# A change to a kernel

A Trainium2 kernel in Tile. Each change is traced through the code before it is run; then its result is given, and at the end why.

## The inputs

The reference program's inputs, by name, type and shape:

~~~text
x: float32 [2, 1024, 256]
cond_2048: float32 [2, 512]
cond_1024: float32 [2, 256]
mask_BxS_ik0: int32 [2, 1024]
mask_BxS_ff1: float32 [2, 1024]
L0_cond_ln_g: float32 [256]
L0_cond_ln_b: float32 [256]
L0_cond_ada_w: float32 [768, 512]
L0_cond_ada_b: float32 [768]
L0_cond_in_proj_w: float32 [1024, 256]
L0_cond_conv_w: float32 [512, 4]
L0_cond_conv_b: float32 [512]
L0_cond_x_proj_w: float32 [96, 512]
L0_cond_dt_proj_w: float32 [512, 64]
L0_cond_dt_proj_b: float32 [512]
L0_cond_A_log: float32 [512, 16]
L0_cond_D_param: float32 [512]
L0_cond_out_proj_w: float32 [256, 512]
L1_cond_norm1_g: float32 [256]
L1_cond_norm1_b: float32 [256]
L1_cond_norm2_g: float32 [256]
L1_cond_norm2_b: float32 [256]
L1_cond_Wx: float32 [512, 256]
L1_cond_bx: float32 [512]
L1_cond_Wz: float32 [512, 256]
L1_cond_bz: float32 [512]
L1_cond_Wf: float32 [256, 512]
L1_cond_bf: float32 [256]
L1_cond_Wada: float32 [768, 512]
L1_cond_bada: float32 [768]
L1_cond_Wc1: float32 [512, 512]
L1_cond_bc1: float32 [512]
L1_cond_Wc2: float32 [512, 512]
L1_cond_bc2: float32 [512]
L1_cond_Wdbc1: float32 [96, 512]
L1_cond_Wdt1: float32 [512, 64]
L1_cond_bdt1: float32 [512]
L1_cond_Alog1: float32 [512, 16]
L1_cond_Dp1: float32 [512]
L1_cond_Wdbc2: float32 [96, 512]
L1_cond_Wdt2: float32 [512, 64]
L1_cond_bdt2: float32 [512]
L1_cond_Alog2: float32 [512, 16]
L1_cond_Dp2: float32 [512]
L2_cond_norm_scale: float32 [256]
L2_cond_norm_bias: float32 [256]
L2_cond_Wq: float32 [256, 256]
L2_cond_bq: float32 [256]
L2_cond_Wk: float32 [256, 256]
L2_cond_bk: float32 [256]
L2_cond_Wv: float32 [256, 256]
L2_cond_bv: float32 [256]
L2_cond_film_emb_W: float32 [512, 512]
L2_cond_film_emb_b: float32 [512]
L2_cond_film_norm_scale: float32 [256]
L2_cond_film_norm_bias: float32 [256]
L2_cond_film_out_W: float32 [256, 256]
L2_cond_film_out_b: float32 [256]
L3_cond_norm_w: float32 [256]
L3_cond_norm_b: float32 [256]
L3_cond_q_w: float32 [256, 256]
L3_cond_q_b: float32 [256]
L3_cond_k_w: float32 [256, 256]
L3_cond_k_b: float32 [256]
L3_cond_v_w: float32 [256, 256]
L3_cond_v_b: float32 [256]
L3_cond_emb_w: float32 [512, 512]
L3_cond_emb_b: float32 [512]
L3_cond_sb_norm_w: float32 [256]
L3_cond_sb_norm_b: float32 [256]
L3_cond_out_w: float32 [256, 256]
L3_cond_out_b: float32 [256]
~~~

## The kernel

This version passes the check below. Parts that the changes do not touch are left out, as marked.

~~~python
from contextlib import ExitStack
import concourse.bass as bass
import concourse.tile as tile
from concourse import mybir
from concourse._compat import with_exitstack
from concourse.bass import ts
from concourse.bass_utils import run_bass_kernel_spmd
from concourse.masks import make_identity
F32 = mybir.dt.float32
I32 = mybir.dt.int32
AF = mybir.ActivationFunctionType
ALU = mybir.AluOpType
AX = mybir.AxisListType
B, T, D, DI, N, R = 2, 1024, 256, 512, 16, 64
H, DH = 16, 16
P = 128
NT = T // P
NS, DS = 4, 32
# ... lines 19 to 25 stand in the diff
    ("ln_g0", 2), ("ln_b0", 2), ("ada_b0", 4), ("conv_w", 16), ("conv_b", 4),
    ("dt_b0", 4), ("D0", 4), ("Alog0", 64),
    ("n2g", 2), ("n2b", 2), ("bx", 4), ("bz", 4), ("bc1", 4), ("bc2", 4),
    ("dt_b1", 4), ("dt_b2", 4), ("D1", 4), ("D2", 4), ("Alog1", 64), ("Alog2", 64),
    ("ng2", 2), ("nb2", 2), ("bk2", 2), ("emb_b2", 4), ("fg2", 2), ("fb2", 2),
    ("ng3", 2), ("nb3", 2), ("bq3", 4), ("bk3", 4), ("emb_b3", 4), ("fg3", 2), ("fb3", 2),
    ("mask3", 16),
):
    _COLS[_name] = (_NCOLS, _n)
    _NCOLS += _n
_ROWS = {n: i for i, n in enumerate(("bf1", "bq2", "bv2", "bo2", "bv3", "bo3"))}
@with_exitstack
def kernel_body(ctx: ExitStack, tc: tile.TileContext, a: dict, out: bass.AP):
# ... lines 39 to 58 stand in the diff
        return dram.tile(list(shape), F32, tag=name, name=name)
    work = [0]
    def mm(o, w, x, **kw):
        work[0] += x.shape[-1]
        nc.tensor.matmul(o, w, x, **kw)
    def flip(o, x):
        work[0] += P // 2
        nc.tensor.transpose(o, x, ident)
    cols = const.tile([P, _NCOLS], F32, tag="cols", name="cols")
    nc.sync.dma_start(cols, a["cols"])
    cT = const.tile([P, 4, B], F32, tag="cT", name="cT")
    nc.sync.dma_start(cT, a["condT"])
    mcol_i = const.tile([P, B * NT], I32, tag="mcol_i", name="mcol_i")
    nc.sync.dma_start(mcol_i, a["mask_i_cols"])
    ident = const.tile([P, P], F32, tag="ident", name="ident")
    make_identity(nc, ident)
# ... lines 75 to 80 left out
    blk = const.tile([P, P], F32, tag="blk", name="blk")
    nc.gpsimd.memset(blk, 1.0)
    blk3 = blk.rearrange("p (j i) -> p j i", i=DH)
    nc.gpsimd.affine_select(
        out=blk3, in_=blk3, compare_op=ALU.is_ge, fill=0.0, base=0,
        pattern=[[-DH, 8], [0, DH]], channel_multiplier=1,
# ... lines 87 to 91 left out
    sel = const.tile([1, P], F32, tag="sel", name="sel")
# ... lines 93 to 98 left out
    def col(name, i=0, n=1):
        at, size = _COLS[name]
        assert i + n <= size
        return cols[:, at + i : at + i + n]
    def row(name):
        t = small.tile([1, D], F32, tag="row", name="row", bufs=1)
        nc.sync.dma_start(t, a["rows"][:, ts(_ROWS[name], D)])
        return t
# ... lines 107 to 112 left out
    sc = const.tile([P, 4, B], F32, tag="sc", name="sc")
    nc.scalar.activation(sc, cT, AF.Silu)
    def small_t(shape, tag, bufs=2):
        return small.tile(list(shape), F32, tag=tag, name=tag, bufs=bufs)
    def load_k(name, width):
        tiles = []
# ... lines 119 to 125 left out
        ps = bank()
# ... lines 127 to 139 left out
        ps = bank()
# ... lines 141 to 162 left out
    def cond_first():
        w = load_k("ada_w0", 2 * D)
        cond["aff0"] = affine(cond_cols(w, "ada_b0", 4), 2, 0, "ln_g0", "ln_b0", "aff0")
        def gates():
            scb = spread_cond()
            brow, w = abuf((1, D)), abuf((P, 4, D))
# ... lines 169 to 174 left out
            for b in range(B):
                cond["gate0"].append(
# ... lines 177 to 180 left out
    def cond_later():
        scb = spread_cond()
        brow = abuf((1, 3 * D))
        nc.sync.dma_start(brow, a["ada_row1"])
        w = load_k("ada_w1", 3 * D)
        g1 = abuf((P, 2, D))
        nc.sync.dma_start(g1[:, 0, :], a["norm1_g"].partition_broadcast(P))
        nc.sync.dma_start(g1[:, 1, :], a["norm1_b"].partition_broadcast(P))
        yield
        for b in range(B):
            o = cond_rows(w, scb, brow, 0, b, f"shift1_{b}")
            yield
# ... lines 193 to 199 stand in the diff
            nc.gpsimd.tensor_tensor(s, s, g1[:, 0, :], ALU.mult)
            cond["s1"].append(s)
            cond["o1"].append(o)
            yield
        for i in (2, 3):
            w = load_k(f"emb_w{i}", 2 * D)
            cond[f"aff{i}"] = affine(
# ... lines 207 to 215 stand in the diff
        nc.sync.dma_start(t, a[name])
        return t
    def positions(src, i):
        return src[ts(i, 512), :].rearrange("(t p) d -> p t d", p=P)
    def pipe(*pairs):
        last = None
# ... lines 222 to 227 stand in the diff
        yield
    def stats(src):
        mv = small_t((P, 4, 2), "mv", 4)
        for j in range(4):
            st = small_t((P, 6), "st", 4)
            nc.vector.bn_stats(st, src[:, j, :])
            nc.vector.bn_aggr(mv[:, j, :], st)
        return mv
    def root(mv):
        r = small_t((P, 4), "rstd", 4)
        nc.scalar.activation(r, mv[:, :, 1], AF.Ln, bias=eps)
        nc.scalar.activation(r, r, AF.Exp, scale=-0.5)
        return r
    def refine(mv, r):
        q = small_t((P, 4), "newt", 4)
        nc.vector.scalar_tensor_tensor(q, mv[:, :, 1], EPS, r, ALU.add, ALU.mult)
        nc.vector.tensor_tensor(q, q, r, ALU.mult)
        nc.vector.tensor_scalar(q, q, -0.5, 1.5, ALU.mult, ALU.add)
        nc.vector.tensor_tensor(r, r, q, ALU.mult)
        nc.vector.scalar_tensor_tensor(q, mv[:, :, 0], -1.0, r, ALU.mult, ALU.mult)
        return q
    def scaled(src, r, q):
        o = abuf((P, 4, D))
        for j in range(4):
            nc.scalar.activation(
                o[:, j, :], src[:, j, :], AF.Identity,
                bias=q[:, j : j + 1], scale=r[:, j : j + 1],
            )
        return o
    def normed(src, res):
        mvs = []
        for t in src:
            mvs.append(stats(t))
            yield
        rs = [root(mv) for mv in mvs]
        yield
        qs = [refine(mv, r) for mv, r in zip(mvs, rs)]
        yield
# ... lines 266 to 285 stand in the diff
        for k in range(n):
            mm(
                ps, w[:, k, wat + m * P : wat + (m + 1) * P], src[k][:, ts(ch, 512)],
# ... lines 289 to 297 stand in the diff
                res.append(abuf())
            kw = {} if bias is None else {"bias": bias(m)}
            nc.scalar.activation(res[-1][:, ts(ch, 512)], ps, AF.Identity, **kw)
        def leave(m):
            if func is AF.Silu:
                silu(res[-1])
            if to is not None:
                nc.sync.dma_start(to[ts(m, P), :], res[-1])
            if not keep:
                res.pop()
            if count is not None:
                count.append(m)
        ps = project(w, wat, src, 0, 0)
        yield
        for m in range(4):
            take(m, 0, ps)
            ps = project(w, wat, src, m, 1)
            yield
            take(m, 1, ps)
            if m < 3:
                ps = project(w, wat, src, m + 1, 0)
            if func is AF.Silu:
# ... lines 320 to 322 left out
    def by_position(w, src, t2, bias=None):
        ps = bank().rearrange("p (t d) -> p t d", t=2)
        n = len(src)
        for i in range(2):
            for k in range(n):
                mm(
                    ps[:, i, :], src[k][:, ts(2 * t2 + i, P)], w[:, k, :],
                    start=(k == 0), stop=(bias is None and k == n - 1),
                )
            if bias is not None:
                mm(ps[:, i, :], ones, bias, start=False, stop=True)
# ... lines 334 to 347 stand in the diff
        return t
    def ssm_inputs(key, u, w_xp, w_dt, dt_b, st):
        dbl = abuf((R + 2 * N, T))
        def low(ch):
            ps = bank()
            for k in range(4):
                mm(
                    ps[: R + 2 * N, :], w_xp[:, k, :], u[k][:, ts(ch, 512)],
# ... lines 356 to 358 left out
        def take(ch, ps):
            nc.scalar.copy(dbl[:, ts(ch, 512)], ps[: R + 2 * N, :])
        yield from pipe(*(
            (lambda ch=ch: low(ch), lambda ps, ch=ch: take(ch, ps)) for ch in range(2)
        ))
        st["bc"] = dbuf((2 * N, T), f"bc_{key}")
        nc.sync.dma_start(st["bc"], dbl[R : R + 2 * N, :])
        st["dt"] = dbuf((2, DI, T), f"dt_{key}")
        def high(d, ch):
            ps = bank()
            mm(ps, w_dt[:, ts(d, P)], dbl[:R, ts(ch, 512)], start=True, stop=True)
            return ps
        def parts(d, ch, ps, dt, dtu):
            nc.scalar.activation(dt[:, ts(ch, 512)], ps, AF.Abs, bias=col(dt_b, d))
            nc.scalar.activation(dtu[:, ts(ch, 512)], ps, AF.Relu, bias=col(dt_b, d))
        ps = high(0, 0)
        yield
        for d in range(4):
            dt, dtu = abuf(), abuf()
# ... lines 378 to 392 left out
    def layer0(b, st):
# ... lines 394 to 400 left out
        xn = [abuf() for _ in range(2)]
# ... lines 402 to 436 left out
    def layer1(b, x0, st1, st2):
        mz = []
        xn = []
# ... lines 440 to 448 left out
        def first():
            while not written[b]:
                yield 2 * T
            xt = [abuf((P, 4, D)) for _ in range(2)]
            for i in range(2):
                nc.sync.dma_start(xt[i], positions(x0, i))
            w_xz = weight("xz_w", 2, 2 * DI)
            st1["x"] = dbuf((T, D), f"x1{b}")
            yield 2 * T
            skip = []
            yield from normed(xt, skip)
            for v in skip:
                nc.vector.tensor_tensor(v, v, twice(cond["s1"][b], 4), ALU.mult)
                nc.gpsimd.tensor_tensor(v, v, twice(cond["o1"][b], 4), ALU.add)
                yield
            o = []
            yield from normed(skip, o)
            for i, v in enumerate(skip):
                nc.gpsimd.tensor_tensor(v, v, twice(cond["gate1"][b], 4), ALU.mult)
                nc.gpsimd.tensor_tensor(xt[i], xt[i], v, ALU.add)
                nc.sync.dma_start(positions(st1["x"], i), xt[i])
                yield
            xn.extend(abuf() for _ in range(2))
            yield from channels(
                o, xn, AF.Identity, lambda c: col("n2g", c), lambda c: col("n2b", c)
            )
            yield from projected(
                w_xz, DI, xn, AF.Identity, lambda m: col("bz", m), mz
            )
            st2["g"] = dbuf((DI, T), f"g1{b}")
            yield from projected(
                w_xz, 0, xn, AF.Silu, lambda m: col("bx", m), [], False, st2["g"], st2["gates"]
# ... lines 481 to 487 stand in the diff
            xr = small_t((P, 2, D), "xr")
            nc.sync.dma_start(xr, part(src, t2))
# ... lines 490 to 501 stand in the diff
    class Behind:
        def __init__(self):
            self.queue = []
            self.credit = 0
        def add(self, *steps):
            self.queue.extend(steps)
        def first(self, steps):
            self.queue.insert(0, steps)
        def step(self):
            while self.queue:
# ... lines 512 to 518 stand in the diff
        def slot(self, columns):
# ... lines 520 to 525 stand in the diff
                self.step()
    behind = Behind()
    class Scan:
        def __init__(self, key, nA, Dp, rev, gate, add=None):
            self.st = {"key": key, "have": [], "gates": []}
            self.nA, self.Dp, self.rev, self.gate, self.add = nA, Dp, rev, gate, add
            self.bc = [[None] * NK, [None] * NK]
            self.sp, self.ys, self.rest, self.res = {}, {}, {}, []
        def load_bc(self, k):
            for w in range(2):
                t = bcp.tile([P, T], F32, tag="bc", name="bc")
                at = w * N + k * NS
                nc.sync.dma_start(
                    t,
                    self.st["bc"][at : at + NS, :].unsqueeze(0).to_broadcast([DS, NS, T]),
                )
                self.bc[w][k] = t
        def load_spread(self, c, w):
            behind.until(lambda: len(self.st["have"]) > c // 4)
            t = spread.tile([P, T], F32, tag=f"sp{w}", name=f"sp{w}")
            nc.sync.dma_start(
                t,
                self.st["dt"][w, c * DS : (c + 1) * DS, :]
                .unsqueeze(1).to_broadcast([DS, NS, T]),
            )
            self.sp[c, w] = t
        def load_rest(self, d):
            srcs = {"u": self.st["u"]}
            if self.add is not None:
                srcs["y"] = self.add.st["y"]
# ... lines 556 to 566 left out
        def decay(self, c, k):
            dA = wide("dA")
            at = c * NK + k
# ... lines 570 to 575 left out
        def tile(self, c, k, dA, e):
            far = k % 2 == 1 and c % 2 == 0
            h = e if far else dA
            if self.rev:
                nc.vector.tensor_tensor_scan(
                    h[:, ::-1], dA[:, ::-1], e[:, ::-1], 0.0, ALU.mult, ALU.add
                )
            else:
                nc.vector.tensor_tensor_scan(h, dA, e, 0.0, ALU.mult, ALU.add)
            eng = nc.gpsimd if far else nc.vector
            eng.tensor_tensor(e, h, self.bc[1][k], ALU.mult)
# ... lines 587 to 599 left out
        def fold(self, d, cp, k, es):
            for ch in range(2):
                for j, e in enumerate(es):
                    at = (2 * cp + j) * DS
# ... lines 604 to 607 left out
        def finish(self, d):
            t = yp.tile([P, T], F32, tag="y", name="y")
            if self.gate:
                nc.vector.tensor_tensor(t, self.ys[d], self.rest[d]["g"], ALU.mult)
                self.res.append(t)
            else:
                if d == 0:
                    self.st["y"] = dbuf((DI, T), f"y_{self.st['key']}")
                nc.scalar.copy(t, self.ys[d])
                nc.sync.dma_start(self.st["y"][ts(d, P), :], t)
    def chain(scans, rates, after):
# ... lines 619 to 622 left out
        made = {"decay": {}, "inputs": {}}
        def ahead(n, kind):
# ... lines 625 to 632 left out
        def following(p):
            q = p - pairs[p][3] + NK
            if q < len(pairs):
                i, d, cp, _ = pairs[q]
# ... lines 637 to 650 left out
        for p, (i, d, cp, k) in enumerate(pairs):
# ... lines 652 to 662 left out
            ahead(2 * p + 2, "inputs")
            if k == 2 and nxt:
                nxt[0].load_spread(nxt[1] + 1, 1)
            ahead(2 * p + 1, "decay")
            if p:
                fold(p - 1)
            first = cp == 0 and k == 0
            ended = first and p and ((i, d - 1) if d else (i - 1, 3))
            if ended and not scans[ended[0]].gate:
                scans[ended[0]].finish(ended[1])
            behind.slot(rates[i])
            s.tile(4 * d + 2 * cp, k, made["decay"].pop(2 * p), made["inputs"][2 * p])
            if ended:
                if scans[ended[0]].gate:
                    scans[ended[0]].finish(ended[1])
# ... lines 678 to 681 left out
            ahead(2 * p + 2, "decay")
            if k == 2 and nxt:
                nxt[0].load_spread(nxt[1] + 1, 0)
            ahead(2 * p + 3, "inputs")
            behind.slot(rates[i])
            s.tile(4 * d + 2 * cp + 1, k, made["decay"].pop(2 * p + 1), made["inputs"][2 * p + 1])
            if final and i + 1 < len(scans):
                scans[i + 1].load_bc(k)
# ... lines 690 to 798 stand in the diff
                rq[:, ts(t2, 2), :].rearrange("p t h -> p (t h)").unsqueeze(2)
# ... lines 800 to 908 stand in the diff
        s20 = Scan("20", negA[2], "D2", True, True, s10)
        s11 = Scan("11", negA[1], "D1", False, False)
        s21 = Scan("21", negA[2], "D2", True, True, s11)
        p00, p01 = layer0(0, s00.st), layer0(1, s01.st)
        p10, p20 = layer1(0, x0[0], s10.st, s20.st)
        p11, p21 = layer1(1, x0[1], s11.st, s21.st)
        later = cond_later()
        def out0(b, y):
            yield from residual(
                y, weight("out_w0", 4, D), None, cond["gate0"][b], a["x"][b], x0[b]
            )
            written[b] = True
        def out1(b, x1, y):
            yield from residual(
                y, weight("f_w", 4, D), row("bf1"), cond["gate1"][b], x1, x2[b]
            )
        behind.add(p00)
# ... lines 926 to 931 stand in the diff
            [
                lambda: behind.first(out0(0, s00.res)),
# ... lines 934 to 958 stand in the diff
    def cols(v):
        return v.reshape(-1, P).T
    def cols2(v):
        return v.reshape(-1, P, v.shape[1]).transpose(1, 0, 2).reshape(P, -1)
    def states(v):
        o = v.reshape(DI // DS, DS, NK, NS).transpose(1, 3, 0, 2)
        return o.reshape(P, -1)
    def heads(v, const_at=None):
        o = np.zeros((*v.shape[:-1], H, 32), v.dtype)
        o[..., :DH] = v.reshape(*v.shape[:-1], H, DH)
        if const_at is not None:
            o[..., const_at] = 1.0
        return o.reshape(*v.shape[:-1], H * 32)
    by_name = {
# ... lines 973 to 983 left out
        "ng2": cols(f["L2_cond_norm_scale"]), "nb2": cols(f["L2_cond_norm_bias"]),
        "bk2": cols(f["L2_cond_bk"]), "emb_b2": cols(f["L2_cond_film_emb_b"]),
        "fg2": cols(f["L2_cond_film_norm_scale"]), "fb2": cols(f["L2_cond_film_norm_bias"]),
        "ng3": cols(f["L3_cond_norm_w"]), "nb3": cols(f["L3_cond_norm_b"]),
        "bq3": cols(heads(f["L3_cond_q_b"], 17)), "bk3": cols(heads(f["L3_cond_k_b"], 16)),
# ... lines 989 to 1035 left out
~~~

## The check

Each version is built for the chip and then run in the instruction-level simulator with its race detector on. The run must end, and the outputs must be finite and agree with the reference within bounds. A version can fail by a data race, a semaphore race, a deadlock, NaN or inf, wrong values, a read of memory that it has not written, or a refusal by the build. The simulator fills memory that was never written with NaN and refuses most reads of bytes that still belong to an earlier tile. Tile gives a tile its slot at its first write; tiles of one tag take their slots in the order in which the code first writes them, while other ready work may be reordered; a deadlock over slots is found when the kernel is built.

## Change 1, to the kernel above

~~~diff
--- before.py
+++ after.py
@@ -19,7 +19,8 @@
 NK = N // NS
 EPS = 1e-5
 NEG = -1e30
-RATES = (1350, 1250, 700, 950, 760, 800)
+RATES = (1350, 1250, 700, 950, 800, 1400)
+RATES3 = (520, 400)
 _COLS = {}
 _NCOLS = 0
 for _name, _n in (
@@ -39,20 +40,22 @@
     nc = tc.nc
     const = ctx.enter_context(tc.tile_pool(name="const", bufs=1))
     wp = ctx.enter_context(tc.tile_pool(name="wp", bufs=1))
-    act = ctx.enter_context(tc.tile_pool(name="act", bufs=13))
+    act = ctx.enter_context(tc.tile_pool(name="act", bufs=14))
     hbp = ctx.enter_context(tc.tile_pool(name="hbp", bufs=6))
     small = ctx.enter_context(tc.tile_pool(name="small", bufs=2))
     dram = ctx.enter_context(tc.tile_pool(name="dram", bufs=1, space=bass.MemoryType.DRAM))
-    psC = ctx.enter_context(tc.tile_pool(name="psC", bufs=2, space=bass.MemoryType.PSUM))
     home = [act]
-    def abuf(shape=(P, T), dtype=F32):
-        return home[0].tile(list(shape), dtype, tag="act", name="act_t")
-    wides = []
-    def wide(tag="wide"):
-        bufs = {"dA": 2, "ys": 1, "wide": 3}[tag]
-        return wides[-1].tile([P, T], F32, tag=tag, name=f"{tag}_t", bufs=bufs)
-    def bank():
-        return psC.tile([P, 512], F32, tag="bank", name="bank_t")
+    def abuf(shape=(P, T), dtype=F32, pool=None):
+        return (pool or home[0]).tile(list(shape), dtype, tag="act", name="act_t")
+    psum = []
+    def wide(tag):
+        bufs = {"dA": 2, "ys": 1}[tag]
+        return psum[-1].tile([P, T], F32, tag=tag, name=f"{tag}_t", bufs=bufs)
+    def bank(tag=None):
+        tag = tag or mode["bank"]
+        return psum[-1].tile([P, 512], F32, tag=tag, name=f"{tag}_t", bufs=banks[tag])
+    banks = {"bank": 2, "av": 1, "sc": 6}
+    mode = {"bank": "bank", "part": False, "least": 640}
     def hb():
         return hbp.tile([P, T], F32, tag="hb", name="hb_t")
     def dbuf(shape, name):
@@ -193,7 +196,7 @@
             s = cond_rows(w, scb, brow, D, b, f"scale1_{b}")
             yield
             cond["gate1"].append(cond_rows(w, scb, brow, 2 * D, b, f"gate1_{b}"))
-            t = small_t((P, D), "t")
+            t = small_t((P, 2, D), "t2", 1)[:, 0, :]
             nc.gpsimd.tensor_scalar(s, s, 1.0, None, ALU.add)
             nc.gpsimd.tensor_tensor(t, s, g1[:, 1, :], ALU.mult)
             nc.gpsimd.tensor_tensor(o, o, t, ALU.add)
@@ -207,9 +210,11 @@
                 cond_cols(w, f"emb_b{i}", 4), 0, 2, f"fg{i}", f"fb{i}", f"aff{i}"
             )
             yield
-    def weight(name, k, width):
+    def weight(name, k, width, at=0):
         t = wp.tile([P, k, width], F32, tag=f"w{k * width}", name=f"w_{name}")
-        nc.sync.dma_start(t, a[name].rearrange("(k p) m -> p k m", p=P))
+        nc.sync.dma_start(
+            t, a[name].rearrange("(k p) m -> p k m", p=P)[:, :, at : at + width]
+        )
         return t
     def weight64(name):
         t = wp.tile([R, DI], F32, tag="dt", name=f"w_{name}")
@@ -222,6 +227,8 @@
         for make, use in pairs:
             if last is not None:
                 last[0](last[1])
+                if mode["part"]:
+                    yield
             last = (use, make())
             yield
         last[0](last[1])
@@ -266,20 +273,28 @@
         for t, r, q in zip(src, rs, qs):
             res.append(scaled(t, r, q))
             yield
-    def channels(src, dst, func, scale, bias):
+    def silu(t):
+        nc.scalar.activation(t, t, AF.Silu)
+        nc.scalar.preload_act_table_set("natural_log_exp_and_others")
+    def channels(src, dst, func, scale, bias, halves=(0, 1)):
         def turn(i, c):
             ps = bank()
             for j in range(4):
-                flip(ps[:, ts(j, P)], src[i][:, j, ts(c, P)])
+                flip(ps[:, ts(j, P)], src[halves.index(i)][:, j, ts(c, P)])
             return ps
         def take(i, c, ps):
             nc.scalar.activation(
-                dst[c][:, ts(i, 512)], ps, func, bias=bias(c), scale=scale(c)
-            )
-        return pipe(*(
+                dst[c][:, ts(i, 512)], ps, AF.Identity, bias=bias(c), scale=scale(c)
+            )
+        yield from pipe(*(
             (lambda i=i, c=c: turn(i, c), lambda ps, i=i, c=c: take(i, c, ps))
-            for i in range(2) for c in range(2)
+            for i in halves for c in range(2)
         ))
+        if func is AF.Silu:
+            done = slice(512 * halves[0], 512 * halves[-1] + 512)
+            nc.scalar.activation(dst[0][:, done], dst[0][:, done], func)
+            silu(dst[1][:, done])
+            yield
     def project(w, wat, src, m, ch):
         ps = bank()
         n = len(src)
@@ -289,9 +304,6 @@
                 start=(k == 0), stop=(k == n - 1),
             )
         return ps
-    def silu(t):
-        nc.scalar.activation(t, t, AF.Silu)
-        nc.scalar.preload_act_table_set("natural_log_exp_and_others")
     def projected(w, wat, src, func, bias, res, keep=True, to=None, count=None):
         def take(m, ch, ps):
             if ch == 0:
@@ -334,14 +346,6 @@
         return ps
     def twice(v, n=2):
         return v.unsqueeze(1).to_broadcast([P, n, D])
-    def heads4(w, src):
-        pair = [wide() for _ in range(2)]
-        for j in range(4):
-            r = slice(32 * j, 32 * j + 32)
-            nc.tensor.matmul(
-                pair[j // 2][:, ts(j % 2, 512)], w(r), src(r), start=True, stop=True
-            )
-        return pair
     def diag(v, name):
         t = small_t((P, P), name, 1 if name != "dgD" else 2)
         nc.gpsimd.tensor_scalar(t, ident, v, None, ALU.mult)
@@ -481,7 +485,7 @@
             )
             yield from one_way(1, st1)
         return first(), one_way(2, st2)
-    def residual(y, w, bias, gate, src, dst):
+    def residual(y, w, bias, gate, src, dst, t2s=range(NT // 2)):
         def part(v, t2):
             return v[ts(t2, 2 * P), :].rearrange("(t p) d -> p t d", p=P)
         def make(t2):
@@ -490,12 +494,15 @@
             return xr, by_position(w, y, t2, bias)
         def use(t2, v):
             xr, ps = v
-            t = small_t((P, 2, D), "t2")
-            nc.vector.tensor_tensor(t, ps, twice(gate), ALU.mult)
-            nc.gpsimd.tensor_tensor(xr, xr, t, ALU.add)
+            if gate is None:
+                nc.vector.tensor_tensor(xr, xr, ps, ALU.add)
+            else:
+                t = small_t((P, 2, D), "t2", 1)
+                nc.vector.tensor_tensor(t, ps, twice(gate), ALU.mult)
+                nc.gpsimd.tensor_tensor(xr, xr, t, ALU.add)
             nc.sync.dma_start(part(dst, t2), xr)
         return pipe(*(
-            (lambda t2=t2: make(t2), lambda v, t2=t2: use(t2, v)) for t2 in range(NT // 2)
+            (lambda t2=t2: make(t2), lambda v, t2=t2: use(t2, v)) for t2 in t2s
         ))
     x0 = [dbuf((T, D), f"x0{b}") for b in range(B)]
     written = [False] * B
@@ -512,7 +519,7 @@
                 at = work[0]
                 try:
                     least = next(self.queue[0])
-                    return max(work[0] - at, least or 640)
+                    return max(work[0] - at, least or mode["least"])
                 except StopIteration:
                     self.queue.pop(0)
             return 0
@@ -520,6 +527,9 @@
             self.credit = min(self.credit + columns, 2 * T)
             while self.queue and self.credit > 0:
                 self.credit -= self.step()
+        def finish(self, steps):
+            while any(steps is q for q in self.queue):
+                self.step()
         def until(self, done):
             while not done():
                 assert self.queue
@@ -690,109 +700,133 @@
         fold(len(pairs) - 1)
         scans[-1].finish(3)
         after[-1]()
-    def run(steps):
-        for _ in steps:
-            pass
-    def stylize(b, xb, y, aff, w_o, bias, last):
+    def stylize(b, y, aff, w_o, bias, src, dst, halves=(0, 1)):
         s, o = cond[aff]
+        yn = []
+        yield from normed(y, yn)
+        y.clear()
         hT = [abuf() for _ in range(2)]
-        yn = []
-        run(normed(y, yn))
-        run(channels(
-            yn, hT, AF.Silu, lambda c: s[:, c, b : b + 1], lambda c: o[:, c, b : b + 1]
-        ))
-        for t2 in range(NT // 2):
-            ps = by_position(w_o, hT, t2, bias)
-            xs = xb[t2 // 2][:, ts(t2 % 2, 2), :]
-            nc.vector.tensor_tensor(xs, xs, ps, ALU.add)
-            if last:
-                nc.sync.dma_start(
-                    out[b, ts(t2, 2 * P), :].rearrange("(t p) d -> p t d", p=P), xs
-                )
-    def normed_channels(xb, g, bias):
-        xn = [abuf() for _ in range(2)]
+        yield from channels(
+            yn, hT, AF.Silu, lambda c: s[:, c, b : b + 1], lambda c: o[:, c, b : b + 1], halves
+        )
+        yield from residual(
+            hT, w_o, bias, None, src, dst, range(2 * halves[0], 2 * halves[-1] + 2)
+        )
+    def normed_channels(src, g, bias, xn):
+        xb = [abuf((P, 4, D)) for _ in range(2)]
+        for i in range(2):
+            nc.sync.dma_start(xb[i], positions(src, i))
+        yield 2 * T
         o = []
-        run(normed(xb, o))
-        run(channels(o, xn, AF.Identity, lambda c: col(g, c), lambda c: col(bias, c)))
-        return xn
-    def layer2(b, xb, w2):
-        xn = normed_channels(xb, "ng2", "nb2")
-        mneg_i = abuf((P, T), I32)
+        yield from normed(xb, o)
+        xn.extend(abuf() for _ in range(2))
+        yield from channels(o, xn, AF.Identity, lambda c: col(g, c), lambda c: col(bias, c))
+    def layer2(b, src, dst):
+        w2 = weight("w2", 2, 4 * D)
+        xn = []
+        yield from normed_channels(src, "ng2", "nb2", xn)
+        mneg_i, mneg = abuf((P, T), I32), abuf()
         nc.sync.dma_start(mneg_i, a["mask_i"][b].partition_broadcast(P))
-        mneg = abuf()
+        yield 2 * T
         nc.vector.tensor_scalar(mneg, mneg_i, 1.0, NEG, ALU.is_equal, ALU.mult)
         kp = [abuf((P, 4, D)) for _ in range(2)]
         for c in range(2):
             kT = abuf()
-            for ch in range(2):
+            def masked(ch, ps):
                 nc.vector.scalar_tensor_tensor(
-                    kT[:, ts(ch, 512)], project(w2, D, xn, c, ch), col("bk2", c),
-                    mneg[:, ts(ch, 512)], ALU.add, ALU.add,
-                )
-            mx = small.tile([P, 1], F32, tag="kmx", name="kmx")
+                    kT[:, ts(ch, 512)], ps, col("bk2", c), mneg[:, ts(ch, 512)],
+                    ALU.add, ALU.add,
+                )
+            yield from pipe(*(
+                (lambda ch=ch: project(w2, D, xn, c, ch), lambda ps, ch=ch: masked(ch, ps))
+                for ch in range(2)
+            ))
+            mx = small_t((P, 1), "kmx")
             nc.vector.tensor_reduce(mx, kT, AX.X, ALU.max, negate=True)
-            sm = small.tile([P, 1], F32, tag="ksm", name="ksm")
+            yield
+            sm = small_t((P, 1), "ksm")
             nc.scalar.activation(kT, kT, AF.Exp, bias=mx, accum_out=sm)
+            yield
             nc.vector.reciprocal(sm, sm)
             nc.vector.tensor_scalar(kT, kT, sm, None, ALU.mult)
-            for i in range(2):
+            yield
+            def turned(i):
                 ps = bank()
                 for j in range(4):
-                    nc.tensor.transpose(ps[:, ts(j, P)], kT[:, ts(4 * i + j, P)], ident)
-                nc.scalar.copy(
-                    kp[i][:, :, ts(c, P)], ps.rearrange("p (t d) -> p t d", t=4)
-                )
+                    flip(ps[:, ts(j, P)], kT[:, ts(4 * i + j, P)])
+                return ps
+            def put(i, ps):
+                nc.scalar.copy(kp[i][:, :, ts(c, P)], ps.rearrange("p (t d) -> p t d", t=4))
+            yield from pipe(*(
+                (lambda i=i: turned(i), lambda ps, i=i: put(i, ps)) for i in range(2)
+            ))
         r_bv2 = row("bv2")
         vp = [abuf((P, 4, D)) for _ in range(2)]
-        for t2 in range(NT // 2):
-            ps = by_position(w2[:, :, 2 * D : 3 * D], xn, t2, r_bv2)
+        def kept(t2, ps):
             for i in range(2):
                 t = 2 * t2 + i
                 nc.vector.tensor_scalar(
                     vp[t // 4][:, t % 4, :], ps[:, i, :],
                     keep[:, b * NT + t : b * NT + t + 1], None, ALU.mult,
                 )
+        yield from pipe(*(
+            (lambda t2=t2: by_position(w2[:, :, 2 * D : 3 * D], xn, t2, r_bv2),
+             lambda ps, t2=t2: kept(t2, ps))
+            for t2 in range(NT // 2)
+        ))
         r_bq2 = row("bq2")
         qT = [abuf() for _ in range(2)]
-        rq = small.tile([P, NT, H], F32, tag="rq", name="rq")
+        rq = small.tile([P, NT, H], F32, tag="rq", name="rq", bufs=1)
         for t2 in range(NT // 2):
             ps = by_position(w2[:, :, 0:D], xn, t2, r_bq2)
+            yield
             pv = ps.rearrange("p t (h e) -> p (t h) e", e=DH)
-            mx = small.tile([P, 2 * H], F32, tag="qmx", name="qmx")
+            mx = small_t((P, 2 * H), "qmx")
             nc.vector.tensor_reduce(mx, pv, AX.X, ALU.max)
-            q = small.tile([P, 2, D], F32, tag="t2", name="t2")
+            q = small_t((P, 2, D), "t2", 1)
             qv = q.rearrange("p t (h e) -> p (t h) e", e=DH)
             nc.vector.tensor_tensor(
                 qv, pv, mx.unsqueeze(2).to_broadcast([P, 2 * H, DH]), ALU.subtract
             )
+            yield
             nc.scalar.activation(q, q, AF.Exp)
+            yield
+            ps = bank()
+            for c in range(2):
+                for i in range(2):
+                    flip(ps[:, ts(2 * c + i, P)], q[:, i, ts(c, P)])
             rv = rq[:, ts(t2, 2), :].rearrange("p t h -> p (t h)")
             nc.vector.tensor_reduce(rv, qv, AX.X, ALU.add)
             nc.vector.reciprocal(rv, rv)
-            ps = bank()
-            for c in range(2):
-                for i in range(2):
-                    nc.tensor.transpose(ps[:, ts(2 * c + i, P)], q[:, i, ts(c, P)], ident)
+            yield
             for c in range(2):
                 nc.scalar.copy(qT[c][:, ts(t2, 256)], ps[:, ts(c, 256)])
-        at = small.tile([P, 2, P], F32, tag="at", name="at")
-        for c in range(2):
+            yield
+        at = small.tile([P, 2, P], F32, tag="at", name="at", bufs=1)
+        def inner(c):
             ps = bank()
             for t in range(NT):
-                nc.tensor.matmul(
+                mm(
                     ps[:, :P], vp[t // 4][:, t % 4, ts(c, P)], kp[t // 4][:, t % 4, ts(c, P)],
                     start=(t == 0), stop=(t == NT - 1),
                 )
-            nc.vector.tensor_tensor(at[:, c, :], ps[:, :P], blk, ALU.mult)
+            return ps
+        yield from pipe(*(
+            (lambda c=c: inner(c),
+             lambda ps, c=c: nc.vector.tensor_tensor(at[:, c, :], ps[:, :P], blk, ALU.mult))
+            for c in range(2)
+        ))
         y = [abuf((P, 4, D)) for _ in range(2)]
-        for t2 in range(NT // 2):
+        def outer(t2):
             ps = bank()
             for i in range(2):
                 for c in range(2):
-                    nc.tensor.matmul(
+                    mm(
                         ps[:, ts(2 * i + c, P)], qT[c][:, ts(2 * t2 + i, P)], at[:, c, :],
                         start=True, stop=True,
                     )
+            return ps
+        def divided(t2, ps):
             nc.vector.tensor_tensor(
                 y[t2 // 2][:, ts(t2 % 2, 2), :].rearrange("p t (h e) -> p (t h) e", e=DH),
                 ps.rearrange("p (h e) -> p h e", e=DH),
@@ -800,109 +834,194 @@
                 .to_broadcast([P, 2 * H, DH]),
                 ALU.mult,
             )
-        stylize(b, xb, y, "aff2", w2[:, :, 3 * D :], row("bo2"), False)
-    def layer3(b, xb, w_qk, w_vo):
-        xn = normed_channels(xb, "ng3", "nb3")
+        yield from pipe(*(
+            (lambda t2=t2: outer(t2), lambda ps, t2=t2: divided(t2, ps))
+            for t2 in range(NT // 2)
+        ))
+        yield from stylize(b, y, "aff2", w2[:, :, 3 * D :], row("bo2"), src, dst)
+    def layer3(b, src, st):
+        xn = []
+        w_qk, w_v = weight("qk_w3", 2, 2 * DI), weight("vo_w3", 2, D)
+        yield from normed_channels(src, "ng3", "nb3", xn)
         mrow = abuf((1, T))
         nc.sync.dma_start(mrow, a["mask_f"][b : b + 1, :])
-        nc.vector.tensor_scalar(mrow, mrow, 1.0, 1e6, ALU.subtract, ALU.mult)
         r_bv3 = row("bv3")
-        va = []
-        for t2 in range(NT // 2):
+        def masked(t2, ps):
             v = abuf((P, 2, H, 32))
             nc.gpsimd.memset(v, 0.0)
             nc.gpsimd.memset(v[:, :, :, DH : DH + 1], 1.0)
-            ps = by_position(w_vo[:, :, 0:D], xn, t2, r_bv3)
             for i in range(2):
                 nc.vector.tensor_scalar(
                     v[:, i, :, 0:DH], ps[:, i, :].rearrange("p (h e) -> p h e", e=DH),
                     col("mask3", b * NT + 2 * t2 + i), None, ALU.mult,
                 )
-            va.append(v)
-        ya = []
+            st["v"].append(v)
+        yield from pipe(*(
+            (lambda t2=t2: by_position(w_v, xn, t2, r_bv3),
+             lambda ps, t2=t2: masked(t2, ps))
+            for t2 in range(NT // 2)
+        ))
+        nc.vector.tensor_scalar(mrow, mrow, 1.0, 1e6, ALU.subtract, ALU.mult)
+        def keys(g, ch):
+            ps = bank()
+            for k in range(2):
+                mm(
+                    ps, w_qk[:, k, 512 + g * P : 512 + (g + 1) * P], xn[k][:, ts(ch, 512)],
+                    start=(k == 0), stop=False,
+                )
+            mm(ps, sel, mrow[:, ts(ch, 512)], start=False, stop=True)
+            return ps
         for g in range(4):
-            qa, ka = abuf(), abuf()
-            for ch in range(2):
-                nc.scalar.activation(
-                    qa[:, ts(ch, 512)], project(w_qk, 0, xn, g, ch), AF.Identity,
-                    bias=col("bq3", g),
-                )
-                ps = bank()
-                for k in range(2):
-                    nc.tensor.matmul(
-                        ps, w_qk[:, k, 512 + g * P : 512 + (g + 1) * P], xn[k][:, ts(ch, 512)],
-                        start=(k == 0), stop=False,
-                    )
-                nc.tensor.matmul(ps, sel, mrow[:, ts(ch, 512)], start=False, stop=True)
-                nc.scalar.activation(
-                    ka[:, ts(ch, 512)], ps, AF.Identity, bias=col("bk3", g)
-                )
-            mx = abuf((P, NT, P))
-            nc.gpsimd.memset(mx, 0.0)
-            mh = small.tile([P, NT, 2, 4], F32, tag="mh", name="mh")
-            for t in range(NT):
-                for ch in range(2):
-                    pair = heads4(lambda r: qa[r, ts(t, P)], lambda r: ka[r, ts(ch, 512)])
-                    for i in range(2):
-                        nc.vector.tensor_reduce(
-                            mh[:, t, ch, ts(i, 2)],
-                            pair[i].rearrange("p (j k) -> p j k", j=2), AX.X, ALU.max,
-                        )
-            nc.vector.tensor_tensor(
-                mx.rearrange("p t (j i) -> p t j i", i=32)[:, :, :, DH],
-                mh[:, :, 0, :], mh[:, :, 1, :], ALU.max,
-            )
-            for ch in range(2):
-                ps = bank()
-                for t in range(4):
-                    nc.tensor.transpose(ps[:, ts(t, P)], mx[:, 4 * ch + t, :], ident)
-                nc.vector.tensor_tensor(
-                    qa[:, ts(ch, 512)], qa[:, ts(ch, 512)], ps, ALU.subtract
-                )
-            def scores(step):
-                ch, t = divmod(step, NT)
-                return heads4(lambda r: ka[r, ts(t, P)], lambda r: qa[r, ts(ch, 512)])
-            yg = abuf()
-            ahead = scores(0)
-            for step in range(2 * NT):
-                ch, t = divmod(step, NT)
-                if t == 0:
-                    av = bank()
-                es = [hb() for _ in range(2)]
-                for e, ps in zip(es, ahead):
-                    nc.scalar.activation(e, ps, AF.Exp)
-                if step + 1 < 2 * NT:
-                    ahead = scores(step + 1)
-                for j in range(4):
-                    nc.tensor.matmul(
-                        av[32 * j : 32 * j + 32, :],
-                        va[t // 2][:, t % 2, 4 * g + j, :], es[j // 2][:, ts(j % 2, 512)],
-                        start=(t == 0), stop=(t == NT - 1),
-                    )
-                if t == NT - 1:
-                    nc.vector.tensor_copy(yg[:, ts(ch, 512)], av)
-            ya.append(yg)
-        y = [abuf((P, 4, D)) for _ in range(2)]
-        for t in range(NT):
+            qa, ka = [abuf(pool=act if b else None) for _ in range(2)]
+            def put(o, ch, bias, ps):
+                nc.scalar.activation(o[:, ts(ch, 512)], ps, AF.Identity, bias=bias)
+            yield from pipe(
+                *((lambda ch=ch: project(w_qk, 0, xn, g, ch),
+                   lambda ps, ch=ch: put(qa, ch, col("bq3", g), ps)) for ch in range(2)),
+                *((lambda ch=ch: keys(g, ch),
+                   lambda ps, ch=ch: put(ka, ch, col("bk3", g), ps)) for ch in range(2)),
+            )
+            st["qk"].append((qa, ka))
+            yield
+    def last(b, st, src, i):
+        w_o = weight("vo_w3", 2, D, D)
+        y = [abuf((P, 4, D))]
+        def turn(t):
             ps = bank()
             for g in range(4):
-                nc.tensor.transpose(ps[:, ts(g, P)], ya[g][:, ts(t, P)], ident)
+                flip(ps[:, ts(g, P)], st["y"][g][:, ts(t, P)])
+            return ps
+        def divide(t, ps):
             pv = ps.rearrange("p (h e) -> p h e", e=32)
-            rs = small.tile([P, H, 1], F32, tag="rs", name="rs")
+            rs = small_t((P, H, 1), "rs")
             nc.vector.reciprocal(rs, pv[:, :, DH : DH + 1])
             nc.vector.tensor_tensor(
-                y[t // 4][:, t % 4, :].rearrange("p (h e) -> p h e", e=DH),
+                y[0][:, t % 4, :].rearrange("p (h e) -> p h e", e=DH),
                 pv[:, :, 0:DH], rs.to_broadcast([P, H, DH]), ALU.mult,
             )
-        stylize(b, xb, y, "aff3", w_vo[:, :, D:], row("bo3"), True)
+        yield from pipe(*(
+            (lambda t=t: turn(t), lambda ps, t=t: divide(t, ps))
+            for t in range(4 * i, 4 * i + 4)
+        ))
+        yield from stylize(b, y, "aff3", w_o, row("bo3"), src, out[b], (i,))
+    def attention(sts, done):
+        groups = [(b, g) for b in range(B) for g in range(4)]
+        mx, mh = {}, {}
+        def qk(n):
+            b, g = groups[n]
+            behind.until(lambda: len(sts[b]["qk"]) > g)
+            return sts[b]["qk"][g]
+        def score(n, step, j, top):
+            qa, ka = qk(n)
+            r = slice(32 * j, 32 * j + 32)
+            at, wide_at = divmod(step, 2) if top else divmod(step, NT)[::-1]
+            w, x = (qa, ka) if top else (ka, qa)
+            ps = bank("sc")
+            nc.tensor.matmul(
+                ps, w[r, ts(at, P)], x[r, ts(wide_at, 512)], start=True, stop=True
+            )
+            return ps
+        def top(n, step, j, ps):
+            t, ch = divmod(step, 2)
+            if n not in mh:
+                mh[n] = small.tile([P, NT, 2, 4], F32, tag="mh", name="mh", bufs=2)
+            nc.vector.tensor_reduce(mh[n][:, t, ch, j : j + 1], ps, AX.X, ALU.max)
+        def maxima(n, half):
+            h = slice(4 * half, 4 * half + 4)
+            nc.vector.tensor_tensor(
+                tops.rearrange("p t (j i) -> p t j i", i=32)[:, :, :, DH],
+                mh[n][:, h, 0, :], mh[n][:, h, 1, :], ALU.max,
+            )
+            yield
+            ps = bank("sc")
+            for t in range(4):
+                flip(ps[:, ts(t, P)], tops[:, t, :])
+            yield
+            qa = qk(n)[0]
+            nc.vector.tensor_tensor(
+                qa[:, ts(half, 512)], qa[:, ts(half, 512)], ps, ALU.subtract
+            )
+            yield
+        tops = abuf((P, 4, P))
+        nc.gpsimd.memset(tops, 0.0)
+        def sums(n, step, es):
+            b, g = groups[n]
+            ch, t = divmod(step, NT)
+            if t == 0:
+                sums.av = bank("av")
+            for j in range(4):
+                nc.tensor.matmul(
+                    sums.av[32 * j : 32 * j + 32, :],
+                    sts[b]["v"][t // 2][:, t % 2, 4 * g + j, :], es[j // 2][:, ts(j % 2, 512)],
+                    start=(t == 0), stop=(t == NT - 1),
+                )
+            if t == NT - 1:
+                if ch == 0:
+                    sts[b]["y"].append(abuf())
+                nc.vector.tensor_copy(sts[b]["y"][-1][:, ts(ch, 512)], sums.av)
+        late = None
+        half1 = None
+        for n in range(-1, len(groups)):
+            has_e, has_m = n >= 0, n + 1 < len(groups)
+            rate = RATES3[max(n, 0) // 4]
+            half0 = None
+            for step in range(2 * NT):
+                if half1 is not None:
+                    next(half1)
+                if step == 9 and has_m:
+                    half0 = maxima(n + 1, 0)
+                if half0 is not None and step < 12:
+                    next(half0)
+                es = [hb() for _ in range(2)] if has_e else None
+                for part in range(2):
+                    e = [2 * part, 2 * part + 1]
+                    m = [2 - 2 * part, 3 - 2 * part]
+                    if not has_m:
+                        e, m = (range(4), []) if part == 0 else ([], [])
+                    if not has_e:
+                        e, m = ([], range(4)) if part == 0 else ([], [])
+                    made = []
+                    for i in range(4):
+                        for js, kind in ((e, False), (m, True)):
+                            if i < len(js):
+                                ps = score(n + 1 if kind else n, step, js[i], kind)
+                                made.append((kind, js[i], ps))
+                    for kind, j, ps in made:
+                        if kind:
+                            top(n + 1, step, j, ps)
+                        else:
+                            nc.scalar.activation(
+                                es[j // 2][:, ts(j % 2, 512)], ps, AF.Exp
+                            )
+                    if part == 0 and late is not None:
+                        sums(*late)
+                        if late[0] % 4 == 3 and late[1] == NT - 1:
+                            done(late[0] // 4, 0)
+                        late = None
+                    behind.slot(rate)
+                if has_e:
+                    late = (n, step, es)
+                if step == 2:
+                    half1 = None
+            if has_m:
+                half1 = maxima(n + 1, 1)
+            if n in (3, 7):
+                sums(*late)
+                late = None
+                done(n // 4, 1)
+        mode.update(bank="sc", part=False)
+        while behind.queue:
+            behind.step()
     x2 = [dbuf((T, D), f"x2{b}") for b in range(B)]
+    x3 = [dbuf((T, D), f"x3{b}") for b in range(B)]
+    ctx.enter_context(tc.manual_schedule())
+    sts = [{"v": [], "qk": [], "y": []} for _ in range(B)]
     with ExitStack() as s:
-        s.enter_context(tc.manual_schedule())
         bcp, spread, fin, yp = [
             s.enter_context(tc.tile_pool(name=n, bufs=k))
             for n, k in (("bcp", 8), ("spread", 3), ("fin", 1), ("yp", 4))
         ]
-        wides.append(s.enter_context(tc.tile_pool(name="psS", bufs=1, space=bass.MemoryType.PSUM)))
+        psum.append(s.enter_context(tc.tile_pool(name="psS", bufs=1, space=bass.MemoryType.PSUM)))
         s00 = Scan("00", negA[0], "D0", False, True)
         s01 = Scan("01", negA[0], "D0", False, True)
         s10 = Scan("10", negA[1], "D1", False, False)
@@ -926,6 +1045,7 @@
         for _ in range(7):
             behind.step()
         behind.add(cond_first(), p01, later, p10, p20, p11, p21)
+        front = [layer2(0, x2[0], x3[0]), layer3(0, x3[0], sts[0])]
         chain(
             [s00, s01, s10, s20, s11, s21],
             RATES,
@@ -934,25 +1054,22 @@
                 lambda: behind.first(out0(1, s01.res)),
                 lambda: None,
                 lambda: behind.first(out1(0, s10.st["x"], s20.res)),
+                lambda: behind.add(*front),
                 lambda: None,
-                lambda: behind.first(out1(1, s11.st["x"], s21.res)),
             ],
         )
-        while behind.queue:
-            behind.step()
+        behind.until(lambda: len(sts[0]["qk"]) == 3)
+        steps = out1(1, s11.st["x"], s21.res)
+        behind.first(steps)
+        behind.finish(steps)
     home[0] = ctx.enter_context(tc.tile_pool(name="act2", bufs=20))
-    wides.append(ctx.enter_context(tc.tile_pool(name="psA", bufs=3, space=bass.MemoryType.PSUM)))
-    w2 = weight("w2", 2, 4 * D)
-    xb = []
-    for b in range(B):
-        xb.append([abuf((P, 4, D)) for _ in range(2)])
-        for i in range(2):
-            nc.sync.dma_start(xb[b][i], positions(x2[b], i))
-        layer2(b, xb[b], w2)
-    w_qk = weight("qk_w3", 2, 2 * DI)
-    w_vo = weight("vo_w3", 2, 2 * D)
-    for b in range(B):
-        layer3(b, xb[b], w_qk, w_vo)
+    psum.append(ctx.enter_context(tc.tile_pool(name="psA", bufs=1, space=bass.MemoryType.PSUM)))
+    banks["bank"] = 1
+    mode.update(part=True, least=320)
+    def done(b, half):
+        behind.add(last(b, sts[b], x3[b], half))
+    behind.add(layer2(1, x2[1], x3[1]), layer3(1, x3[1], sts[1]))
+    attention(sts, done)
 def _layout(i):
     import numpy as np
     f = {k: np.asarray(v) for k, v in i.items()}
~~~

### Trace

**Step 1. The hunks.**
- `RATES` changes its last entries, and `RATES3 = (520, 400)` is new.
- `act` goes from 13 to 14 slots. `psC` goes away. `bank()` takes tags `bank` 2 (later 1), `av` 1 and `sc` 6 in `psum[-1]`.
- `t` in `cond_later` becomes a slice of tag `t2`, bufs 1.
- `weight` gains `at`. `pipe` gains an extra yield under `mode["part"]`.
- `silu` moves up. `channels` becomes a generator with `halves`.
- `residual` gains `gate is None` and `t2s`.
- `Behind` gains `finish`.
- `stylize`, `normed_channels`, `layer2` and `layer3` become generators. `last` and `attention` are new.
- DRAM tiles `x3` are new, and manual scheduling covers the whole remainder.
- The tail adds `front` at `after[4]`, runs `until`, `first` and `finish`, then opens `act2` and `psA`.

**Step 2. PSUM totals.** In `psS`, `dA` is 2 x 2 banks, `ys` is 2 and `bank` is 2, which makes 8. In `psA`, 1 + 1 + 6 makes 8. Both fit, provided `psS` is finished before `psA` is used.

**Step 3. SBUF growth.** `act` adds 4 KiB. Tag `w512` adds 2 KiB if no earlier tile uses it. `t`, `t2`, `rq` and `at` give back about 5.5 KiB. The net is small, and the full total cannot be formed from the printed lines.

**Step 4. `residual` and `channels` with one half.** For `last(b, ..., 1)`, `halves=(1,)`. Then `src[halves.index(1)]` is `src[0]`, `dst[c][:, 512:1024]` is written, `done` is 512:1024, and `t2s` is `range(2, 4)`. `by_position` reads column blocks 4 to 7, all of them written. `nc.vector.tensor_tensor(xr, xr, ps, ALU.add)` has one PSUM input and an SBUF output, which is legal.

**Step 5. Single `bank` slot.** Does any body hold two banks? `pipe` calls `last[0](last[1])` before `make()`. In the q loop of `layer2`, the subtract that last reads the first `ps` is emitted before `ps = bank()` again. One slot suffices.

**Step 6. Row tiles and banks.** `score` takes rows 32j and gives each head its own `sc` bank. `sums` writes four column tiles of one `av` bank with K=128, so each quadrant has its own accumulation group. The Trainium skill (PSUM) says `first_mm` clears only the quadrants written, so the four starts do not disturb each other.

**Step 7. Order of the maxima.** Half 0 starts at step 9. Steps 0 to 7 have filled t = 0..3, both `ch`. It subtracts from `qa[:, 0:512]` at step 11, while top scores then read column blocks from t = 4 on. Half 1 runs in steps 0 to 2 of the next n, and `qa[:, 512:]` is first used as the moving operand at step 8. With `mh` bufs 2, groups n and n+1 coexist. The values are right.

**Step 8. `av` and `done`.** `late` for n=3, step 7 is summed at step 8, then `done(0, 0)` runs. After n=3, `sums(*late)` and `done(0, 1)` run. `y` has four entries by then.

**Step 9. How far does `front` get in the last scan?** There are 64 slots at 1400, which gives 89600 columns. `layer2(0)` costs about 61300. `layer3(0)` costs 8448 for normalization and 6144 for values, then 5760 per group. The third append would come at about 93200. So `until(lambda: len(sts[0]["qk"]) == 3)` is reached from below, and equality with 3 is not skipped. The generator is then paused at the yield after the append of g=2, with no bank pending.

**Step 10. `act` slots at that pause.** `xn` holds 2, `v` 4 and `mrow` 1, and three pairs hold 6. That makes 13 of 14. The design expects g=3 of batch 0 to take `home[0]` after it has become `act2`.

**Step 11. Does `finish(steps)` stop exactly at the end of `out1`?** `first` puts `steps` before the paused `layer3(0)`. `finish` calls `step()` while `steps` is in the queue. The last `next` of `out1` performs the final use and raises `StopIteration`. `step` catches it with `self.queue.pop(0)`, does not return, and goes round `while self.queue:`. The next head is `layer3(0)`, so `least = next(self.queue[0])` runs it once more, inside the `with`.

**Step 12. What that extra trip does.** g becomes 3. `qa, ka = [abuf(pool=act if b else None) ...]` has b=0, so the pool is `home[0]`, which is still `act`. Both tiles belong to `act`. Then `pipe` calls `project(w_qk, 0, xn, 3, 0)`, where `ps = bank()` comes from `psS`. The matmuls are emitted and the generator yields. The `with` then closes `psS` while that `ps` is unread. Its reader, `put(qa, 0, ...)`, comes only in the first `behind.slot` of `attention`, after `psA` has been opened over the same banks.

**Step 13. Slots after it.** `put(qa, 0)` takes the 14th `act` slot. The first `put(ka, 0)` needs a 15th. Who could give one back?
- `xn` and `mrow` are still read by `keys(3, 1)`. That call is emitted after this `put`, and its `bank` (now 1 slot) is freed only by this `put`.
- The `qk` pairs 0 to 2 are read by scores of n = 0, 1, 2.
- The four `v` tiles are read by `sums` up to n=3.

With manual scheduling the write of `ka` on ScalarE stands in front of the `Exp` activations of n=0, which those releases need. The queue is strict FIFO by the Trainium skill (PSUM). The write waits for releases that come only after it, so this is a cycle.

**Step 14. Timing of that `put`.** Three groups of steps at costs 1024, 320, 1024, 320 against 520 per slot put it within the first ten slots or so, inside n=-1. Group 0 is not finished by then. `qk(0)` and `qk(3)` do not change this order, so the cycle holds.

**Step 15. Batch 1 in `act`.** Had g=3 gone to `act2`, four slots would be free for groups 0 and 1, and groups 2 and 3 come in n=3, after pairs 0 and 1 are released. Nothing further fails there.

**Step 16. Weights and rows.** `w2048`, `w512` and `row` are single slots used by generators that the queue runs in sequence. `out1(1)` uses `w1024` and `row` only after the last read of `r_bv3`. These close.

**Step 17. Weighing.** The fault is the extra trip of `step` inside `finish`. It places a 15th live tile in a 14-slot pool, and also leaves a `psS` bank live across the close. The slot cycle is certain from the program order and is found at the build. The stale bank could instead show as a refusal or as a read of released bytes, depending on how the builder treats a closed pool. A deadlock over slots is the forecast.

Verdict before the run: it deadlocks (chance of passing: 17 in 100).

### Result

The version deadlocked.

~~~text
DeadlockException: Deadlock detected!
Tile w_w2_6950 (needed by I-6951, InstDMACopy from kernel.py::215) is waiting for a slot of tag 'w2048' of pool 'wp' (bufs=1); all of that tag's slots are held by w_qk_w3_6438.
Tile act_t_6845 (needed by I-6920, InstActivation from kernel.py::877) is waiting for a slot of tag 'act' of pool 'act' (bufs=14); all of that tag's slots are held by act_t_6549, act_t_6550, act_t_6591, act_t_6612, act_t_6630, act_t_6652, act_t_6672, act_t_6688, act_t_6689, act_t_6732, act_t_6733, act_t_6752, act_t_6753, act_t_6844.
Tile bank_t_6921 (needed by I-6922, InstMatmult from kernel.py::66) is waiting for a slot of tag 'bank' of pool 'psA' (bufs=1); all of that tag's slots are held by bank_t_6904.
If the tiles on a line above must be live at the same time, raise bufs= for their tag or give some of them another tag.
  line 1149, in kernel: with tile.TileContext(nc) as tc:
~~~

## Trying a fix

Steps 11 to 13 name it. The `act` line's last holder, act_t_6844, is `qa` of g=3; act_t_6845 is its `ka`. The `psA` line's waiting bank_t_6921 and the `wp` line's held w_qk_w3_6438 are consequences. `finish` must run `steps` alone.

~~~diff
--- before.py
+++ after.py
@@ -529,6 +529,7 @@
                 self.credit -= self.step()
         def finish(self, steps):
-            while any(steps is q for q in self.queue):
-                self.step()
+            for _ in steps:
+                pass
+            self.queue.remove(steps)
         def until(self, done):
             while not done():
~~~

`layer3(0)` stays paused until `home[0]` is `act2`, so g=3 takes two of its 20 slots, its banks come from `psA`, and 13 of 14 `act` slots stay held. In `act2`, `layer2(1)` peaks near 10 tiles beside `tops`, that pair and up to four `y`, about 17. Batch 1's first two pairs fit the four `act` slots freed. The risk is a second fault in the long, so far unreached `attention` part; a pass is likelier than not. Chance of passing: 72 in 100.

The patched version passed the check.

The run confirms the repair for the check (the patched version was not run on a chip). It cures the fault: `out1` is exhausted without a call of `step()`, so g=3 waits for `act2`. No planned overlap is given up, and the printed code shows no second place to mend. The `psA` line is not only a consequence: `keys(3, 1)`, which needs bank_t_6921, makes the last reads of `xn` and `mrow`, so that wait also keeps three `act` slots held, as step 13 has it. "the four `act` slots freed" is false: `xn` and `mrow` free three, and the fourth was already free. The forecast's peaks in `act2` were not measured; by the printed code `layer2(1)` holds at most 8 tiles at once (`xn`, `kp`, `vp` and `qT`), not near 10, which makes at most 15 with the others named.

## Why change 1 failed

The rule that decides is over slots: a first write cannot take a slot while every slot of its tag holds a tile whose last use comes later in an order that waits for that write. It comes from Tile's handing out of slots, and the build reports it.

Before the change no generator was paused across the switch of pools. `while behind.queue:` emptied the queue inside the `with`, and `layer2` and `layer3` ran only after `home[0]` had become `act2`.

On a chip. The build stops while the instructions are being ordered, so no program exists and nothing reaches a chip.

The trace in hindsight. The forecast was right, by the true cause. Step 11 decided it, following `pop(0)` round the loop into another `next`; steps 10, 12 and 13 made the count that the message bears out.

Step 14 is false in "costs 1024, 320, 1024, 320": from the pause the steps before `put(ka, 0)` cost 320, 1024, 320 and 1536, since `keys` issues three 512-column matmuls. The sum is 3200, about seven slots of 520 from zero credit, so its conclusion stands.

Steps 9 and 11 overlook the `yield` that closes `pipe`. In step 9 each of the 15 pipes up to the third append costs 640 more, 9600 in all, so that append comes later still and the conclusion holds. In step 11 the final use of `out1` comes one `next` earlier, and the last `next` only raises `StopIteration`; the extra trip is the same.

Step 15's "come in n=3" was not worked out; the pass bears out that nothing further fails there. Step 17's doubt about the stale `psS` bank, raised in step 12, is not reported by the message; the patched version does not have it, because the paused generator is not resumed inside the `with`.

To carry over. When a change drains one generator through a shared queue whose step skips exhausted entries and runs the next, check which generator gets the extra trip and which pools it allocates from just before those pools are switched.
